# A change to a kernel

A Trainium2 kernel in raw Bass. Each change is traced through the code before it is run; then its result is given, and at the end why.

## The inputs

From the reference program:

~~~python
kernel_name = 'mk_adj_preln_d4_adj_r2_574c8e'
~~~

The reference program's inputs, by name, type and shape:

~~~text
x: float32 [4096, 128]
adj: float32 [4096, 4096]
L0_gnn_W: float32 [128, 128]
L0_gnn_a: float32 [64]
L1_gnn_W_self: float32 [128, 128]
L1_gnn_W_neigh: float32 [128, 128]
L2_gnn_W_msg: float32 [128, 128]
L2_gnn_b_msg: float32 [128]
L2_gnn_W_ih: float32 [384, 128]
L2_gnn_W_hh: float32 [384, 128]
L2_gnn_b_ih: float32 [384]
L2_gnn_b_hh: float32 [384]
L3_gnn_embed: float32 [128, 128]
L3_gnn_layer: float32 [256, 128]
L3_gnn_embed_bias: float32 [128]
L3_gnn_layer_bias: float32 [128]
~~~

## The kernel

This version passes the check below. Parts that the changes do not touch are left out, as marked.

~~~python
import concourse.bass as bass
from concourse import mybir
from contextlib import ExitStack
P = 128
N = 4096
D = 128
NT = N // P
TG = 4
NG = NT // TG
GW = TG * P
HEADS = 4
HD = D // HEADS
SPLIT = 1024.0
EPS_LN = 1e-5
EPS_BALL = 1e-7
MAX_TANH = 1.0 - 1e-6
SERIES_BELOW = 0.25
WIDE_SPREAD = 8.0
PIECE_T = NT // 2
PIECE = PIECE_T * P
NPIECE = 2 * NT
NBUF = 3
DVE_PART = PIECE // 2
ONE_FP8 = float(0x38)
PIECES_STATS, PIECES_PROJ, PIECES_SPLIT, PIECES_MAIN = 1, 1, 1, 5
HI = D + HEADS + 1
LO = D + HEADS
OPW = HI + LO
CHUNKS = N // GW
TURNS_START, TURNS_ROWS, TURNS_MASK, TURNS_LOGITS, TURNS_OUT, TURNS_OPERAND = 3, 11, 3, 3, 4, 7
TURNS_HEAD = 4 + TURNS_LOGITS * CHUNKS + 5 + TURNS_OUT * CHUNKS + 1
TURNS_TILE = TURNS_MASK * CHUNKS + HEADS * TURNS_HEAD
TURN_ROWS = TURNS_START
TURN_ATTEND = TURN_ROWS + TURNS_ROWS * NT
TURN_OPERAND = TURN_ATTEND + TURNS_TILE * NT
TURN_END = TURN_OPERAND + TURNS_OPERAND * NT
MASKED = 1e9
M_SELF, M_NEIGH, M_MSG, M_HR, M_HZ, M_HN, M_EMB, M_TOP, M_BOT = range(9)
NM = 9
M_IH = NM
N_RAW = (NM + 3) * D
R_EMB, R_LAY = 0, D
R_COL = 2 * D
N_ROWS = R_COL + 8
W_TOP = 4096.0
def build_graph_stack(nc, x_rows, adj_pieces, proj, consts0, matrices, vectors, p1_rows, out_rows):
    fp32, fp16, u8, u32 = mybir.dt.float32, mybir.dt.float16, mybir.dt.uint8, mybir.dt.uint32
    fp8 = mybir.dt.float8e4
    ALU = mybir.AluOpType
    ACT = mybir.ActivationFunctionType
    AX = mybir.AxisListType
    import math
    SCALE = 1.0 / math.sqrt(HD)
    with ExitStack() as ctx:
        def sb(name, shape, dt):
            return ctx.enter_context(nc.sbuf_tensor(name, shape, dt))
        def sem(name):
            return ctx.enter_context(nc.semaphore(name))
        adj = sb("adj", [P, NT, NT, P], u8)
        x = sb("x", [P, NT, D], fp32)
        hs_a = sb("hs_a", [P, NT, 2, D], fp16)
        region_op = sb("region_op", [P, NT * OPW], fp16)
        region_st = sb("region_st", [P, NBUF * PIECE], fp32)
        ident = sb("ident", [P, D], fp32)
# ... lines 65 to 87 left out
        def take_words(n):
            at[0] += n
            return region_st[:, at[0] - n:at[0]]
# ... lines 91 to 95 left out
        def work():
            return take_words(GW)
        aT16, msgT, rT, zT, dT, row16, h3T16, z_rows = [work() for _ in range(8)]
# ... lines 99 to 103 left out
        h3T16 = h3T16.bitcast(fp16).rearrange("p (a n) -> p a n", a=2)
        row16 = row16.bitcast(fp16).rearrange("p (a t d) -> p a t d", a=2, t=TG)
        p1_sb = rowbuf[:, 0:GW]
        p1_in = region_st[:, work0 + 2 * GW:work0 + 4 * GW]
        junk = w[:].rearrange("p t h -> p (t h)")
        junk8 = junk.bitcast(u8)
        b3e, b3l = vec[:, R_EMB:R_EMB + D], vec[:, R_LAY:R_LAY + D]
        b_msg = vec[:, R_COL:R_COL + 1]
        b_ih, b_hh = vec[:, R_COL + 1:R_COL + 4], vec[:, R_COL + 4:R_COL + 7]
        def col4(i):
            return scr[:, 4 * i:4 * i + 4]
        def tiles(v):
            return v.rearrange("p (t d) -> p t d", d=D)
        def tile(v, t):
            return v[:, t * D:(t + 1) * D]
        (NRM, CL, LNP, LNM, PP, SER, MASK, AT, KAP, SSH, SSE, DOT, NE_H, NE_E, NE_Z, N2, TH, ALF, XY, X2, TT,
         NUM, DEN, CA, CB, SSZ, SSA, BETA, SSC, COEF) = range(30)
        dve_junk = small[:, 80:208].bitcast(u8)
        STEPS_2, STEPS_3 = 75, 49
        y2e, y2l, brz, b_hn = scr[:, 128:129], scr[:, 129:130], scr[:, 130:132], scr[:, 132:133]
        top, w_scale, w_unscale = scr[:, 133:142], scr[:, 142:151], scr[:, 151:160]
        w_unsplit = scr[:, 160:169]
# ... lines 126 to 144 left out
        acc = ctx.enter_context(nc.psum_tensor("acc", [P, 8, GW], fp32))
        agg = acc[:, 0:2, :]
        bank = [acc[:, i, :] for i in range(8)]
        tr16 = bank[2].bitcast(fp16).rearrange("p (a n) -> p a n", a=2)
        S = {n: sem(n) for n in (
# ... lines 150 to 154 left out
            "top_ready", "topall_ready", "w16_ready", "odd_ready", "odd_sum", "flag_ready", "turn", "gen_in",
            "pre_tr", "pre_hT", "agg_full", "aThi_ready", "aT_ready", "l1_self", "l1_neigh",
            "msg_full", "msg_ready", "gates_full", "rz_ready", "t_ready", "n_ready", "u_ready", "uT_full",
            "relu_ready", "row16hi_ready", "row16_ready", "ssh_ready", "h3_tr", "h3T_ready", "emb_full", "p1_ready", "p1_out", "p1_in",
            "nrmh_ready", "nrme_ready", "nrmz_ready", "sqe_ready", "sqz_ready", "ln_in", "ln_out", "th_in", "th_out",
            "z_ready", "coef_ready", "zs_ready", "bhi_ready", "norms_full", "ssa_ready", "ssc_ready", "p2_full", "v_ready",
            "x4_ready", "out_done")}
        landing = [sem(f"landing{b}") for b in range(NBUF)]
        block = ctx.enter_context(nc.Block())
        def tile_of(g, t):
            return bass.ds(g * TG + t, 1)
        def group_of(g):
            return bass.ds(g * TG, TG)
        class Steps:
            def __init__(self, eng, s):
                self.eng, self.s, self.base, self.g, self.per, self.k = eng, s, 0, 0, 0, 0
            def loop(self, g, per):
                self.g, self.per, self.k = g, per, 0
            def end(self, trips):
                assert self.k == self.per, (self.k, self.per)
                self.base += trips * self.per
                self.g, self.per, self.k = 0, 0, 0
            def step(self, ins):
                ins.then_inc(self.s, 1)
                self.k += 1
                if not self.per:
                    self.base, self.k = self.base + 1, 0
            def settle(self):
                self.eng.wait_ge(self.s, self.base + self.g * self.per + self.k)
            def link(self, ins):
                self.step(ins)
                self.settle()
# ... lines 187 to 195 left out
            def relay_and_refill(r, n_of, b):
                nxt = (b + 1) % NBUF
                sp.wait_ge(landing[nxt], 16 * r + (32 if nxt == 0 else 16))
                sp.sem_inc(S["landed"], 1)
                sp.wait_ge(S["conv_v"], n_of + 1)
                sp.wait_ge(S["conv_s"], n_of + 1)
                sp.dma_start(stage[:, b, :], adj_pieces[bass.ds(n_of + NBUF, 1)].rearrange("a p n -> p (a n)")
                             if not isinstance(n_of, int) else adj_pieces[n_of + NBUF]).then_inc(landing[b], 16)
# ... lines 204 to 231 left out
            sp.sem_inc(S["p1_out"], 16)
            with sp.Fori(0, NG) as g:
                sp.wait_ge(S["p1_ready"], g + 1)
                sp.dma_start(p1_rows[:, group_of(g), :], tiles(p1_sb)).then_inc(S["p1_out"], 16)
            sp.wait_ge(S["p1_out"], 16 * NG + 16)
            sp.wait_ge(S["uT_full"], NG)
            def fetch_p1(g):
                buf = p1_in[:, bass.ds(g % 2 * GW, GW)] if not isinstance(g, int) else p1_in[:, g % 2 * GW:(g % 2 + 1) * GW]
                sp.dma_start(tiles(buf), p1_rows[:, group_of(g), :]).then_inc(S["p1_in"], 16)
            def store(g):
                sp.wait_ge(S["x4_ready"], g + 1)
                sp.dma_start(out_rows[:, group_of(g), :], x[:, group_of(g), :]).then_inc(S["out_done"], 16)
# ... lines 244 to 254 left out
        def _(dve):
            v = nc.vector
            me = Steps(dve, S["dve_step"])
            def copy(dst, src):
                return v.tensor_scalar(dst, src, 1.0, None, ALU.mult)
            def convert(n):
                dve.wait_ge(S["landed"], n + 1)
                adj_flat = adj[:].rearrange("p i j n -> p (i j n)")
                src = region_st[:, bass.ds((n % NBUF) * PIECE, DVE_PART)]
                v.tensor_scalar(adj_flat[:, bass.ds(n * PIECE, DVE_PART)], src, ONE_FP8, None, ALU.mult).then_inc(S["conv_v"], 1)
            def anchor():
                v.memset(small[:, 50:51], 0.0)
            def statistics(g):
                anchor()
                for t in range(TG):
                    me.step(v.bn_stats(st[:, t, :], x[:, tile_of(g, t), :].rearrange("p a d -> p (a d)")))
                me.settle()
                anchor()
                for t in range(TG):
                    me.step(v.bn_aggr(mv[:, t, :], st[:, t, :]))
                me.settle()
                me.step(copy(mean[:, group_of(g)].rearrange("p (t a) -> p t a", a=1), mv[:, :, 0:1]))
                v.tensor_scalar(rs[:, group_of(g)].rearrange("p (t a) -> p t a", a=1), mv[:, :, 1:2], EPS_LN,
                                1.0 / SPLIT ** 2, ALU.add, ALU.mult).then_inc(S["ve_ready"], 1)
            def normalised(g, dst, steps=True):
                for t in range(TG):
                    last = v.tensor_scalar(dst(t), x[:, tile_of(g, t), :].rearrange("p a d -> p (a d)"),
                                           mean[:, tile_of(g, t)],
                                           rs[:, tile_of(g, t)], ALU.subtract, ALU.mult)
                    if steps and t < TG - 1:
                        me.step(last)
                return last
# ... lines 287 to 305 left out
            def early_rows(g):
                normalised(g, lambda t: xn_early[:, bass.ds(g % 2, 1), t, :].rearrange("p a d -> p (a d)")
                           if not isinstance(g, int) else xn_early[:, g % 2, t, :], steps=False).then_inc(S["xn0_ready"], 1)
# ... lines 309 to 364 left out
            def operand(g, count, xnew, hs):
                dve.wait_ge(S["rs_ready"], g + NG + count + 1)
                normalised(g, lambda t: xnew[:, t, :]).then_inc(S["xnew_ready"], 1)
                dve.wait_ge(S["hi_ready"], g + count + 1)
                dve.wait_ge(S["xnew_ready"], g + count + 1)
                v.scalar_tensor_tensor(hs[:, group_of(g), 1, :], xnew, 0.0, hs[:, group_of(g), 0, :],
                                       ALU.max, ALU.subtract).then_inc(S["hs_ready"], 1)
                dve.wait_ge(S["hs_ready"], g + count + 1)
# ... lines 373 to 379 left out
                def row_of(v3, i):
                    return v3[:, bass.ds(i, 1), :].rearrange("p a d -> p (a d)")
                def tile_statistics(i, at, scale):
                    dve.wait_ge(turn, at)
                    anchor()
                    v.bn_stats(gst, row_of(x, i)).then_inc(turn, 1)
                    dve.wait_ge(turn, at + 1)
                    anchor()
                    v.bn_aggr(gmv, gst).then_inc(turn, 1)
                    dve.wait_ge(turn, at + 2)
                    v.tensor_scalar(grs, gmv[:, 1:2], EPS_LN, scale, ALU.add, ALU.mult).then_inc(turn, 1)
                    dve.wait_ge(turn, at + 4)
                    v.tensor_scalar(gxn, row_of(x, i), gmv[:, 0:1], grs, ALU.subtract, ALU.mult).then_inc(turn, 1)
# ... lines 393 to 495 left out
            def low_aggregate(g, count):
                dve.wait_ge(S["aThi_ready"], g + count + 1)
                src = agg[:, bass.ds((g + count) % 2, 1), :].rearrange("p a n -> p (a n)")
                v.scalar_tensor_tensor(aT16[:, 1, :], src, 1.0 / SPLIT, aT16[:, 0, :], ALU.mult,
                                       ALU.subtract).then_inc(S["aT_ready"], 1)
# ... lines 501 to 514 left out
            C = col4
            def artanh_start(nrm):
                me.step(v.tensor_scalar(C(NRM), nrm, EPS_BALL, None, ALU.max))
                v.tensor_scalar(C(CL), nrm, EPS_BALL, MAX_TANH, ALU.max, ALU.min).then_inc(S["ln_in"], 1)
            def artanh_series(count):
                dve.wait_ge(S["ln_in"], count)
                me.link(v.tensor_tensor(C(PP), C(CL), C(CL), ALU.mult))
                me.step(v.reciprocal(C(KAP), C(NRM)))
                me.link(v.tensor_scalar(C(SER), C(PP), 1.0 / 11, None, ALU.mult))
                for k in (9, 7, 5, 3):
                    me.link(v.scalar_tensor_tensor(C(SER), C(SER), 1.0 / k, C(PP), ALU.add, ALU.mult))
                me.step(v.scalar_tensor_tensor(C(SER), C(SER), 1.0, C(CL), ALU.add, ALU.mult))
                me.step(v.tensor_scalar(C(MASK), C(CL), SERIES_BELOW, None, ALU.is_lt))
            def artanh_finish(dst, count):
                dve.wait_ge(S["ln_out"], count)
                me.link(v.tensor_tensor(C(AT), C(LNP), C(LNM), ALU.subtract))
                me.link(v.scalar_tensor_tensor(C(SER), C(AT), -0.5, C(SER), ALU.mult, ALU.add))
                me.link(v.tensor_tensor(C(SER), C(SER), C(MASK), ALU.mult))
                me.link(v.scalar_tensor_tensor(C(AT), C(AT), 0.5, C(SER), ALU.mult, ALU.add))
                me.link(v.tensor_tensor(dst, C(AT), C(KAP), ALU.mult))
            def dots(e_tiles, bias, scale):
                for t in range(TG):
                    me.step(v.tensor_tensor_reduce(out=tile(dve_junk, t), in0=e_tiles(t), in1=bias, scale=scale,
                                                   scalar=0.0, op0=ALU.mult, op1=ALU.add, accum_out=C(DOT)[:, t:t + 1]))
            def exp_argument(kappa):
                me.link(v.tensor_tensor(C(N2), C(NE_E), kappa, ALU.mult))
                v.tensor_scalar(C(N2), C(N2), EPS_BALL, None, ALU.max).then_inc(S["th_in"], 1)
            def sum_coefficients(kappa, th_count, y2):
                dve.wait_ge(S["th_in"], th_count)
                me.link(v.reciprocal(C(ALF), C(N2)))
                me.link(v.tensor_tensor(C(ALF), C(ALF), kappa, ALU.mult))
                dve.wait_ge(S["th_out"], th_count)
                me.link(v.tensor_tensor(C(ALF), C(ALF), C(TH), ALU.mult))
                me.step(v.tensor_tensor(C(XY), C(ALF), C(DOT), ALU.mult))
                me.link(v.tensor_tensor(C(X2), C(ALF), C(ALF), ALU.mult))
                me.step(v.tensor_scalar(C(TT), C(XY), 2.0, 1.0, ALU.mult, ALU.add))
                me.link(v.tensor_tensor(C(X2), C(X2), C(SSE), ALU.mult))
                me.step(v.scalar_tensor_tensor(C(NUM), C(TT), y2, C(ALF), ALU.add, ALU.mult))
                me.step(v.scalar_tensor_tensor(C(DEN), C(X2), y2, C(TT), ALU.mult, ALU.add))
                me.link(v.tensor_scalar(C(CB), C(X2), -1.0, 1.0, ALU.mult, ALU.add))
                me.link(v.tensor_scalar(C(DEN), C(DEN), EPS_BALL, None, ALU.max))
                me.link(v.reciprocal(C(DEN), C(DEN)))
                me.step(v.tensor_tensor(C(CA), C(NUM), C(DEN), ALU.mult))
                me.link(v.tensor_tensor(C(CB), C(CB), C(DEN), ALU.mult))
            def ball_rows(e_tiles, bias):
                for t in range(TG):
                    me.step(v.tensor_scalar(tile(z_rows, t), e_tiles(t), C(CA)[:, t:t + 1], None, ALU.mult))
                me.settle()
                for t in range(TG):
                    last = v.scalar_tensor_tensor(tile(z_rows, t), bias, C(CB)[:, t:t + 1], tile(z_rows, t), ALU.mult, ALU.add)
                    if t < TG - 1:
                        me.step(last)
                last.then_inc(S["z_ready"], 1)
            def layer2(a, b):
                A, B = a is not None, b is not None
                if A:
                    low_aggregate(a, NG)
                if B:
                    dve.wait_ge(S["sqe_ready"], b + 1)
                    dots(lambda t: tile(bank[3], t), b3e, w_unsplit[:, M_EMB:M_EMB + 1])
                    dve.wait_ge(S["nrmh_ready"], b + 1)
                    artanh_start(C(NE_H))
                    me.step(copy(ssh[:, group_of(b)], C(SSH)))
                    artanh_series(b * 2 + 1)
                    artanh_finish(C(SSC), b * 2 + 1)
                    dve.wait_ge(S["nrme_ready"], b + 1)
                    exp_argument(C(SSC))
                if A:
                    dve.wait_ge(S["gates_full"], a + 1)
                    dve.wait_ge(S["rz_ready"], a + 1)
                    me.link(v.scalar_tensor_tensor(rT, bank[7], b_hn, rT, ALU.add, ALU.mult))
                    v.scalar_tensor_tensor(rT, rT, w_unsplit[:, M_HN:M_HN + 1], bank[6], ALU.mult,
                                           ALU.add).then_inc(S["t_ready"], 1)
                if B:
                    sum_coefficients(C(SSC), b + 1, y2e)
                    me.link(v.tensor_scalar(C(CA), C(CA), w_unsplit[:, M_EMB:M_EMB + 1], None, ALU.mult))
                if A:
                    dve.wait_ge(S["n_ready"], a + 1)
                    me.link(v.scalar_tensor_tensor(dT, hT16[:, 0, :], 1.0 / SPLIT, rT, ALU.mult, ALU.subtract))
                    me.link(v.scalar_tensor_tensor(dT, hT16[:, 1, :], 1.0 / SPLIT, dT, ALU.mult, ALU.add))
                    me.link(v.tensor_tensor(zT, zT, dT, ALU.mult))
                    v.tensor_tensor(zT, zT, rT, ALU.add).then_inc(S["u_ready"], 1)
                if B:
                    ball_rows(lambda t: tile(bank[3], t), b3e)
                if A:
                    dve.wait_ge(S["uT_full"], a + 1)
                    me.link(v.tensor_tensor(x[:, group_of(a), :], x[:, group_of(a), :], tiles(bank[2]), ALU.add))
                    statistics(a)
                if B:
                    dve.wait_ge(S["nrmz_ready"], b + 1)
                    artanh_start(C(NE_Z))
                    artanh_series(b * 2 + 2)
                if A:
                    dve.wait_ge(S["rs_ready"], a + 3 * NG + 1)
                    normalised(a, lambda t: tile(dT, t)).then_inc(S["xnew_ready"], 1)
                if B:
                    artanh_finish(C(BETA), b * 2 + 2)
                    v.tensor_scalar(C(COEF), C(BETA), SPLIT, None, ALU.mult).then_inc(S["coef_ready"], 1)
                if A:
                    dve.wait_ge(S["row16hi_ready"], a + 1)
                    v.tensor_tensor(row16[:, 1, :, :], tiles(dT), row16[:, 0, :, :], ALU.subtract).then_inc(S["row16_ready"], 1)
                if B:
                    dve.wait_ge(S["bhi_ready"], b + 1)
                    v.tensor_tensor(hs_a[:, group_of(b), 1, :], tiles(z_rows), hs_a[:, group_of(b), 0, :],
                                    ALU.subtract).then_inc(S["hs_ready"], 1)
                    dve.wait_ge(S["hs_ready"], b + 2 * NG + 1)
            layer2(0, None)
            with dve.Fori(1, NG) as g:
                me.loop(g - 1, STEPS_2)
                layer2(g, g - 1)
            me.end(NG - 1)
            layer2(None, NG - 1)
            with dve.Fori(0, NG) as g:
                me.loop(g, STEPS_3)
                low_aggregate(g, 2 * NG)
                dve.wait_ge(S["norms_full"], g + 1)
                copy(C(SSA), bank[5][:, 0:TG]).then_inc(S["ssa_ready"], 1)
                dve.wait_ge(S["nrmh_ready"], g + NG + 1)
                v.tensor_scalar(C(N2), C(NE_H), EPS_BALL, None, ALU.max).then_inc(S["th_in"], 1)
                dve.wait_ge(S["th_in"], g * 2 + NG + 1)
                me.link(v.reciprocal(C(BETA), C(N2)))
# ... lines 636 to 639 left out
                me.link(v.tensor_tensor(C(SSC), C(SSC), C(SSA), ALU.mult))
                v.tensor_tensor(C(SSC), C(SSC), ssh[:, group_of(g)], ALU.add).then_inc(S["ssc_ready"], 1)
                dve.wait_ge(S["p1_in"], g * 16 + 16)
                dve.wait_ge(S["p2_full"], g + 1)
                def vrow(t):
                    return tile(dT, t)
# ... lines 646 to 666 left out
        def _(pool):
            q = nc.gpsimd
            def power(dst, src, half):
                return q.tensor_tensor(dst, src, half, ALU.pow)
            pool.wait_ge(S["consts_set"], 1)
            def inverse_deviation(g, count):
                pool.wait_ge(S["ve_ready"], g + count + 1)
                power(rs[:, group_of(g)], rs[:, group_of(g)], mhalf).then_inc(S["rs_ready"], 1)
# ... lines 675 to 688 left out
            pool.wait_ge(S["top_ready"], 1)
            q.partition_all_reduce(topall, top, P, bass.bass_isa.ReduceOp.max).then_inc(S["topall_ready"], 1)
            with pool.Fori(0, NG) as g:
                inverse_deviation(g, 2 * NG)
            def norm_h(g):
                pool.wait_ge(S["ssh_ready"], g + 1)
                power(col4(NE_H), col4(SSH), phalf).then_inc(S["nrmh_ready"], 1)
            def norm_e(g, count):
                pool.wait_ge(S["sqe_ready"], g + count + 1)
                power(col4(NE_E), col4(SSE), phalf).then_inc(S["nrme_ready"], 1)
            def norm_z(g):
                pool.wait_ge(S["sqz_ready"], g + 1)
                power(col4(NE_Z), col4(SSZ), phalf).then_inc(S["nrmz_ready"], 1)
            inverse_deviation(0, 3 * NG)
            norm_h(0)
            with pool.Fori(1, NG) as g:
                norm_e(g - 1, 0)
                norm_z(g - 1)
                inverse_deviation(g, 3 * NG)
                norm_h(g)
            norm_e(NG - 1, 0)
            norm_z(NG - 1)
            with pool.Fori(0, NG) as g:
                pool.wait_ge(S["ssa_ready"], g + 1)
                power(col4(NE_H), col4(SSA), phalf).then_inc(S["nrmh_ready"], 1)
                pool.wait_ge(S["ssc_ready"], g + 1)
                power(col4(NE_Z), col4(SSC), phalf).then_inc(S["nrmz_ready"], 1)
                norm_e(g, NG)
        @block.scalar
        def _(act):
            a = nc.scalar
            def convert(n):
                act.wait_ge(S["landed"], n + 1)
                adj_flat = adj[:].rearrange("p i j n -> p (i j n)")
                a.activation(adj_flat[:, bass.ds(n * PIECE + DVE_PART, PIECE - DVE_PART)],
                             region_st[:, bass.ds((n % NBUF) * PIECE + DVE_PART, PIECE - DVE_PART)], ACT.Copy,
                             scale=ONE_FP8).then_inc(S["conv_s"], 1)
            def relu_rows_T(g):
                act.wait_ge(S["tr0_full"], g + 1)
                dst = hT_early[:, bass.ds(g % 2, 1), :].rearrange("p a n -> p (a n)") if not isinstance(g, int) else hT_early[:, g % 2, :]
                a.activation(dst, bank[4], ACT.Relu, scale=1.0 / SPLIT).then_inc(S["hT0_ready"], 1)
            def projections(g):
                act.wait_ge(S["xp_full"], g + 1)
                for half in range(2):
                    b = bank[5 + half][:, 0:2 * (D + HEADS)].rearrange("p (t c) -> p t c", c=D + HEADS)
                    a.activation(xp[:, bass.ds(g * TG + 2 * half, 2), :], b[:, :, 0:D], ACT.Copy)
                    last = a.activation(w[:, bass.ds(g * TG + 2 * half, 2), :], b[:, :, D:D + HEADS], ACT.Copy)
                last.then_inc(S["xp_read"], 1)
# ... lines 737 to 756 left out
            def high_part(g, cnt, src, hs, func):
                act.wait_ge(S["xnew_ready"], g + cnt + 1)
                a.activation(hs[:, group_of(g), 0, :], src, func).then_inc(S["hi_ready"], 1)
# ... lines 760 to 764 left out
            def own_rows_T(g, cnt):
                act.wait_ge(S["pre_tr"], g + cnt + 1)
                a.activation(hT16, tr16, ACT.Copy).then_inc(S["pre_hT"], 1)
            def high_aggregate(g, cnt, square):
                act.wait_ge(S["agg_full"], g + cnt + 1)
                src = agg[:, bass.ds((g + cnt) % 2, 1), :].rearrange("p a n -> p (a n)")
                if square:
                    a.activation(msgT, src, ACT.Square, scale=1.0 / SPLIT)
                a.activation(aT16[:, 0, :], src, ACT.Copy, scale=1.0 / SPLIT).then_inc(S["aThi_ready"], 1)
            def square_sums(src, sums, scale=1.0):
                for t in range(TG):
                    last = a.activation(tile(junk8, t), src(t), ACT.Square, scale=scale, accum_out=sums[:, t:t + 1])
                return last
            def logarithms(n):
                act.wait_ge(S["ln_in"], n)
                a.activation(col4(LNP), col4(CL), ACT.Ln, bias=1.0)
                a.activation(col4(LNM), col4(CL), ACT.Ln, bias=1.0, scale=-1.0).then_inc(S["ln_out"], 1)
            def tanh_of(n):
                act.wait_ge(S["th_in"], n)
                a.activation(col4(TH), col4(N2), ACT.Tanh).then_inc(S["th_out"], 1)
            act.wait_ge(S["flag_ready"], 1)
            general = act.value_load(flag, min_val=0, max_val=1)
            with act.If(general > 0):
                with act.Fori(0, NT) as i:
                    for h in range(HEADS):
                        k = CHUNKS * TURNS_MASK + h * TURNS_HEAD + 4 + CHUNKS * TURNS_LOGITS + 2
                        act.wait_ge(S["turn"], i * TURNS_TILE + (TURN_ATTEND + k))
                        a.activation(logits, logits, ACT.Exp, bias=gmax, accum_out=gden).then_inc(S["turn"], 1)
                act.wait_ge(S["turn"], TURN_END + 1)
            with act.Fori(0, NG) as g:
                own_rows_T(g, 0)
                high_aggregate(g, 0, False)
                high_part(g, NG, tiles(dT), hs_b, ACT.Relu)
            def layer2(c, b):
                A, B = c is not None, b is not None
                if B:
                    act.wait_ge(S["emb_full"], b + 1)
                    act.wait_ge(S["p1_out"], b * 16 + 16)
                    a.activation(p1_sb, bank[4], ACT.Copy, scale=w_unsplit[:, M_TOP:M_TOP + 1]).then_inc(S["p1_ready"], 1)
                    square_sums(lambda t: tile(bank[3], t), col4(SSE), w_unsplit[:, M_EMB:M_EMB + 1]).then_inc(S["sqe_ready"], 1)
                if A:
                    own_rows_T(c, NG)
                    high_aggregate(c, NG, False)
                if B:
                    logarithms(b * 2 + 1)
                if A:
                    act.wait_ge(S["msg_full"], c + 1)
                    a.activation(msgT, bank[6], ACT.Relu, bias=b_msg, scale=w_unscale[:, M_MSG:M_MSG + 1]).then_inc(S["msg_ready"], 1)
                    act.wait_ge(S["gates_full"], c + 1)
                    a.activation(rT, bank[4], ACT.Sigmoid, bias=brz[:, 0:1], scale=w_unsplit[:, M_HR:M_HR + 1])
                    a.activation(zT, bank[5], ACT.Sigmoid, bias=brz[:, 1:2], scale=w_unsplit[:, M_HZ:M_HZ + 1]).then_inc(S["rz_ready"], 1)
                if B:
                    tanh_of(b + 1)
                if A:
                    act.wait_ge(S["t_ready"], c + 1)
                    a.activation(rT, rT, ACT.Tanh, bias=b_ih[:, 2:3]).then_inc(S["n_ready"], 1)
                if B:
                    act.wait_ge(S["z_ready"], b + 1)
                    square_sums(lambda t: tile(z_rows, t), col4(SSZ)).then_inc(S["sqz_ready"], 1)
                if A:
                    act.wait_ge(S["xnew_ready"], c + 2 * NG + 1)
                    a.activation(dT, dT, ACT.Relu).then_inc(S["relu_ready"], 1)
                    act.wait_ge(S["relu_ready"], c + 1)
                    a.activation(row16[:, 0, :, :], tiles(dT), ACT.Copy).then_inc(S["row16hi_ready"], 1)
                    square_sums(lambda t: tile(dT, t), col4(SSH), 1.0 / SPLIT).then_inc(S["ssh_ready"], 1)
                if B:
                    logarithms(b * 2 + 2)
                    act.wait_ge(S["coef_ready"], b + 1)
                    act.wait_ge(S["sqz_ready"], b + 1)
                    for t in range(TG):
                        r = tile(z_rows, t)
                        last = a.activation(r, r, ACT.Copy, scale=col4(COEF)[:, t:t + 1])
                    last.then_inc(S["zs_ready"], 1)
                    act.wait_ge(S["zs_ready"], b + 1)
                    a.activation(hs_a[:, group_of(b), 0, :], tiles(z_rows), ACT.Copy).then_inc(S["bhi_ready"], 1)
                if A:
                    act.wait_ge(S["h3_tr"], c + 1)
                    a.activation(h3T16, tr16, ACT.Copy).then_inc(S["h3T_ready"], 1)
            act.wait_ge(S["w16_ready"], 1)
            layer2(0, None)
            with act.Fori(1, NG) as g:
                layer2(g, g - 1)
            layer2(None, NG - 1)
            with act.Fori(0, NG) as g:
                high_aggregate(g, 2 * NG, True)
                tanh_of(g * 2 + NG + 1)
                act.wait_ge(S["v_ready"], g + 1)
                square_sums(lambda t: tile(dT, t), col4(SSE)).then_inc(S["sqe_ready"], 1)
                logarithms(g + 2 * NG + 1)
                tanh_of(g * 2 + NG + 2)
        @block.tensor
        def _(pe):
            mm = nc.tensor.matmul
            adj8 = adj[:].bitcast(fp8)
            def transposes(src, dst):
                for t in range(TG):
                    last = nc.tensor.transpose(dst[:, t * D:(t + 1) * D], src(t), ident[:])
                return last
            def per_tile(srcT, weights, dst):
                for t in range(TG):
                    last = mm(dst[:, t * D:(t + 1) * D], srcT[:, t * D:(t + 1) * D], weights, start=True, stop=True)
                return last
# ... lines 867 to 894 left out
            def split_transposes(src):
                for part in range(2):
                    for t in range(TG):
                        last = nc.tensor.transpose(tr16[:, part, t * D:(t + 1) * D], src(part, t), ident16[:])
                return last
            def rows_times(srcT, m, dst):
                for t in range(TG):
                    for part, other in ((0, 0), (0, 1), (1, 0)):
                        last = mm(tile(dst, t), srcT[:, part, t * D:(t + 1) * D], w16[:, other, m, :],
                                  start=(part + other == 0), stop=(part == 1))
                return last
            def matrix_times(m, srcT, dst, stop=True):
                for other, part in ((0, 0), (0, 1), (1, 0)):
                    last = mm(dst, w16[:, other, m, :], srcT[:, part, :], start=(part + other == 0), stop=(stop and other == 1))
                return last
            def own_transposes(s):
                c = s % NG
                if s == 0:
                    pe.wait_ge(S["w16_ready"], 1)
                hs = hs_a if s < NG else hs_b
                if s >= NG + 1:
                    pe.wait_ge(S["h3T_ready"], s - NG)
                split_transposes(lambda part, t: hs[:, c * TG + t, part, :]).then_inc(S["pre_tr"], 1)
            def own_self(s):
                pe.wait_ge(S["pre_hT"], s + 1)
                if s:
                    pe.wait_ge(S["xnew_ready"], s + NG)
                else:
                    pe.wait_ge(S["w16_ready"], 1)
                rows_times(hT16, M_SELF, bank[4]).then_inc(S["l1_self"], 1)
            def neighbours(s):
                pe.wait_ge(S["aT_ready"], s + 1)
                rows_times(aT16, M_NEIGH, bank[3]).then_inc(S["l1_neigh"], 1)
            def hidden_gates(s):
                pe.wait_ge(S["pre_hT"], s + 1)
                if s > NG:
                    pe.wait_ge(S["p1_ready"], s - NG)
                else:
                    pe.wait_ge(S["hs_ready"], 2 * NG)
                matrix_times(M_HR, hT16, bank[4], stop=False)
                matrix_times(M_HZ, hT16, bank[5], stop=False)
                matrix_times(M_HN, hT16, bank[7])
            def message(s):
                pe.wait_ge(S["aT_ready"], s + 1)
                if s > NG:
                    pe.wait_ge(S["t_ready"], s - NG)
                matrix_times(M_MSG, aT16, bank[6]).then_inc(S["msg_full"], 1)
            def message_gates(s):
                pe.wait_ge(S["msg_ready"], s - NG + 1)
                mm(bank[4], tile(w_ih, 0), msgT, start=False, stop=True)
                mm(bank[5], tile(w_ih, 1), msgT, start=False, stop=True)
                mm(bank[6], tile(w_ih, 2), msgT, start=True, stop=True).then_inc(S["gates_full"], 1)
            def update_back(s):
                pe.wait_ge(S["u_ready"], s - NG + 1)
                for t in range(TG):
                    last = nc.tensor.transpose(tile(bank[2], t), tile(zT, t), ident[:])
                last.then_inc(S["uT_full"], 1)
            def new_transposes(s):
                pe.wait_ge(S["row16_ready"], s - NG + 1)
                split_transposes(lambda part, t: row16[:, part, t, :]).then_inc(S["h3_tr"], 1)
            def embed(s):
                pe.wait_ge(S["h3T_ready"], s - NG + 1)
                if s > NG:
                    pe.wait_ge(S["z_ready"], s - NG)
                rows_times(h3T16, M_EMB, bank[3])
                rows_times(h3T16, M_TOP, bank[4]).then_inc(S["emb_full"], 1)
            def norms(s):
                pe.wait_ge(S["aT_ready"], s + 1)
                for t in range(TG):
                    last = mm(bank[5][:, t:t + 1], tile(msgT, t), ones_col, start=True, stop=True)
                last.then_inc(S["norms_full"], 1)
            def bottom(s):
                if s == 2 * NG:
                    pe.wait_ge(S["z_ready"], NG)
                rows_times(aT16, M_BOT, bank[3]).then_inc(S["p2_full"], 1)
            own = {1: {44: own_transposes, 56: own_self}, 2: {58: own_transposes}, 3: {}}
            after = {1: {8: neighbours},
                     2: {3: hidden_gates, 6: message, 10: message_gates, 28: update_back, 46: new_transposes, 54: embed},
                     3: {6: norms, 9: bottom}}
            pe.wait_ge(S["acc_read"], NG)
            pe.wait_ge(S["odd_ready"], 1)
            mm(bank[0][0:1, 0:1], odd, ones_col, start=True, stop=True).then_inc(S["odd_sum"], 1)
            pe.wait_ge(S["flag_ready"], 1)
            general = pe.value_load(flag, min_val=0, max_val=1)
            with pe.If(general > 0):
# ... lines 980 to 982 left out
                with pe.Fori(0, NT) as i:
                    at = i * TURNS_ROWS + TURN_ROWS
                    pe.wait_ge(turn, at + 6)
                    nc.tensor.transpose(bank[0][:, 0:D], gxn, ident[:]).then_inc(turn, 1)
                    pe.wait_ge(turn, at + 9)
                    mm(bank[1][:, 0:D], tile(pT, 0), gw[:, 0:D], start=True, stop=True).then_inc(turn, 1)
                with pe.Fori(0, NT) as i:
# ... lines 990 to 995 left out
                    for h in range(HEADS):
# ... lines 997 to 1004 left out
                        for c in range(CHUNKS):
                            pe.wait_ge(turn, at + (k + c * TURNS_OUT))
                            transposes(lambda t: logits[:, (c * TG + t) * P:(c * TG + t + 1) * P], bank[3]).then_inc(turn, 1)
                            pe.wait_ge(turn, at + (k + c * TURNS_OUT + 2))
                            for t in range(TG):
# ... lines 1010 to 1013 left out
            for s in range(3 * NG):
# ... lines 1015 to 1019 left out
                for k in range(2 * NT):
                    jt, part = k // 2, k % 2
                    if k and s and k in after[(s - 1) // NG + 1]:
                        after[(s - 1) // NG + 1][k](s - 1)
                    if k in own[layer]:
                        own[layer][k](s)
                    if c == 0 and jt % TG == 0 and part == 0:
                        pe.wait_ge(S["hs_ready"], (layer - 1) * NG + jt // TG + 1)
                    last = mm(dst, hs[:, jt, part, :], adj8[:, c * TG:(c + 1) * TG, jt, :],
                              start=(k == 0), stop=(k == 2 * NT - 1))
# ... lines 1030 to 1032 left out
def kernel(**inputs):
# ... lines 1034 to 1058 left out
    args = [nc.dram_tensor(k, a.shape, _mybir.dt.from_np(a.dtype), kind="ExternalInput").ap() for k, a in arrays.items()]
    p1 = nc.dram_tensor("p1_rows", (P, NT, D), _mybir.dt.float32, kind="Internal").ap()
    out = nc.dram_tensor("out_rows", (P, NT, D), _mybir.dt.float32, kind="ExternalOutput").ap()
# ... lines 1062 to 1065 left out
~~~

## The check

Each version is built for the chip and then run in the instruction-level simulator with its race detector on. The run must end, and the outputs must be finite and agree with the reference within bounds. A version can fail by a data race, a semaphore race, a deadlock, NaN or inf, wrong values, a read of memory that it has not written, or a refusal by the build. The simulator fills memory that was never written with NaN and refuses most reads of bytes that still belong to an earlier tile.

## Change 1, to the kernel above

~~~diff
--- before.py
+++ after.py
@@ -119,7 +119,7 @@
         (NRM, CL, LNP, LNM, PP, SER, MASK, AT, KAP, SSH, SSE, DOT, NE_H, NE_E, NE_Z, N2, TH, ALF, XY, X2, TT,
          NUM, DEN, CA, CB, SSZ, SSA, BETA, SSC, COEF) = range(30)
         dve_junk = small[:, 80:208].bitcast(u8)
-        STEPS_2, STEPS_3 = 75, 49
+        STEPS_2, STEPS_3 = 74, 49
         y2e, y2l, brz, b_hn = scr[:, 128:129], scr[:, 129:130], scr[:, 130:132], scr[:, 132:133]
         top, w_scale, w_unscale = scr[:, 133:142], scr[:, 142:151], scr[:, 151:160]
         w_unsplit = scr[:, 160:169]
@@ -155,7 +155,7 @@
             "top_ready", "topall_ready", "w16_ready", "odd_ready", "odd_sum", "flag_ready", "turn", "gen_in",
             "pre_tr", "pre_hT", "agg_full", "aThi_ready", "aT_ready", "l1_self", "l1_neigh",
             "msg_full", "msg_ready", "gates_full", "rz_ready", "t_ready", "n_ready", "u_ready", "uT_full",
-            "relu_ready", "row16hi_ready", "row16_ready", "ssh_ready", "h3_tr", "h3T_ready", "emb_full", "p1_ready", "p1_out", "p1_in",
+            "relu_ready", "row16hi_ready", "row16_ready", "ssh_ready", "x3_ready", "h3_tr", "h3T_ready", "emb_full", "p1_ready", "p1_out", "p1_in",
             "nrmh_ready", "nrme_ready", "nrmz_ready", "sqe_ready", "sqz_ready", "ln_in", "ln_out", "th_in", "th_out",
             "z_ready", "coef_ready", "zs_ready", "bhi_ready", "norms_full", "ssa_ready", "ssc_ready", "p2_full", "v_ready",
             "x4_ready", "out_done")}
@@ -565,65 +565,70 @@
                     if t < TG - 1:
                         me.step(last)
                 last.then_inc(S["z_ready"], 1)
-            def layer2(a, b):
-                A, B = a is not None, b is not None
+            def layer2(a, b, c):
+                A, B, E = a is not None, b is not None, c is not None
                 if A:
                     low_aggregate(a, NG)
                 if B:
-                    dve.wait_ge(S["sqe_ready"], b + 1)
-                    dots(lambda t: tile(bank[3], t), b3e, w_unsplit[:, M_EMB:M_EMB + 1])
+                    dve.wait_ge(S["row16hi_ready"], b + 1)
+                    v.scalar_tensor_tensor(row16[:, 1, :, :], tiles(dT), 0.0, row16[:, 0, :, :], ALU.max,
+                                           ALU.subtract).then_inc(S["row16_ready"], 1)
+                if E:
+                    dve.wait_ge(S["nrmz_ready"], c + 1)
+                    artanh_start(C(NE_Z))
+                    artanh_series(c * 2 + 2)
+                    artanh_finish(C(BETA), c * 2 + 2)
+                    v.tensor_scalar(C(COEF), C(BETA), SPLIT, None, ALU.mult).then_inc(S["coef_ready"], 1)
+                if B:
                     dve.wait_ge(S["nrmh_ready"], b + 1)
                     artanh_start(C(NE_H))
                     me.step(copy(ssh[:, group_of(b)], C(SSH)))
                     artanh_series(b * 2 + 1)
+                if E:
+                    dve.wait_ge(S["bhi_ready"], c + 1)
+                    v.tensor_tensor(hs_a[:, group_of(c), 1, :], tiles(z_rows), hs_a[:, group_of(c), 0, :],
+                                    ALU.subtract).then_inc(S["hs_ready"], 1)
+                if B:
                     artanh_finish(C(SSC), b * 2 + 1)
-                    dve.wait_ge(S["nrme_ready"], b + 1)
-                    exp_argument(C(SSC))
                 if A:
                     dve.wait_ge(S["gates_full"], a + 1)
                     dve.wait_ge(S["rz_ready"], a + 1)
                     me.link(v.scalar_tensor_tensor(rT, bank[7], b_hn, rT, ALU.add, ALU.mult))
                     v.scalar_tensor_tensor(rT, rT, w_unsplit[:, M_HN:M_HN + 1], bank[6], ALU.mult,
                                            ALU.add).then_inc(S["t_ready"], 1)
-                if B:
-                    sum_coefficients(C(SSC), b + 1, y2e)
-                    me.link(v.tensor_scalar(C(CA), C(CA), w_unsplit[:, M_EMB:M_EMB + 1], None, ALU.mult))
-                if A:
                     dve.wait_ge(S["n_ready"], a + 1)
                     me.link(v.scalar_tensor_tensor(dT, hT16[:, 0, :], 1.0 / SPLIT, rT, ALU.mult, ALU.subtract))
                     me.link(v.scalar_tensor_tensor(dT, hT16[:, 1, :], 1.0 / SPLIT, dT, ALU.mult, ALU.add))
                     me.link(v.tensor_tensor(zT, zT, dT, ALU.mult))
                     v.tensor_tensor(zT, zT, rT, ALU.add).then_inc(S["u_ready"], 1)
                 if B:
-                    ball_rows(lambda t: tile(bank[3], t), b3e)
+                    dve.wait_ge(S["sqe_ready"], b + 1)
+                    dots(lambda t: tile(bank[3], t), b3e, w_unsplit[:, M_EMB:M_EMB + 1])
+                    dve.wait_ge(S["nrme_ready"], b + 1)
+                    exp_argument(C(SSC))
                 if A:
                     dve.wait_ge(S["uT_full"], a + 1)
-                    me.link(v.tensor_tensor(x[:, group_of(a), :], x[:, group_of(a), :], tiles(bank[2]), ALU.add))
+                    v.tensor_tensor(x[:, group_of(a), :], x[:, group_of(a), :], tiles(bank[7]), ALU.add).then_inc(S["x3_ready"], 1)
+                    dve.wait_ge(S["x3_ready"], a + 1)
                     statistics(a)
                 if B:
-                    dve.wait_ge(S["nrmz_ready"], b + 1)
-                    artanh_start(C(NE_Z))
-                    artanh_series(b * 2 + 2)
+                    sum_coefficients(C(SSC), b + 1, y2e)
+                    me.link(v.tensor_scalar(C(CA), C(CA), w_unsplit[:, M_EMB:M_EMB + 1], None, ALU.mult))
                 if A:
                     dve.wait_ge(S["rs_ready"], a + 3 * NG + 1)
                     normalised(a, lambda t: tile(dT, t)).then_inc(S["xnew_ready"], 1)
+                if E:
+                    dve.wait_ge(S["hs_ready"], c + 2 * NG + 1)
                 if B:
-                    artanh_finish(C(BETA), b * 2 + 2)
-                    v.tensor_scalar(C(COEF), C(BETA), SPLIT, None, ALU.mult).then_inc(S["coef_ready"], 1)
-                if A:
-                    dve.wait_ge(S["row16hi_ready"], a + 1)
-                    v.tensor_tensor(row16[:, 1, :, :], tiles(dT), row16[:, 0, :, :], ALU.subtract).then_inc(S["row16_ready"], 1)
-                if B:
-                    dve.wait_ge(S["bhi_ready"], b + 1)
-                    v.tensor_tensor(hs_a[:, group_of(b), 1, :], tiles(z_rows), hs_a[:, group_of(b), 0, :],
-                                    ALU.subtract).then_inc(S["hs_ready"], 1)
-                    dve.wait_ge(S["hs_ready"], b + 2 * NG + 1)
-            layer2(0, None)
-            with dve.Fori(1, NG) as g:
-                me.loop(g - 1, STEPS_2)
-                layer2(g, g - 1)
-            me.end(NG - 1)
-            layer2(None, NG - 1)
+                    ball_rows(lambda t: tile(bank[3], t), b3e)
+            layer2(0, None, None)
+            layer2(1, 0, None)
+            with dve.Fori(2, NG) as g:
+                me.loop(g - 2, STEPS_2)
+                layer2(g, g - 1, g - 2)
+            me.end(NG - 2)
+            layer2(None, NG - 1, NG - 2)
+            layer2(None, None, NG - 1)
             with dve.Fori(0, NG) as g:
                 me.loop(g, STEPS_3)
                 low_aggregate(g, 2 * NG)
@@ -700,12 +705,12 @@
                 pool.wait_ge(S["sqz_ready"], g + 1)
                 power(col4(NE_Z), col4(SSZ), phalf).then_inc(S["nrmz_ready"], 1)
             inverse_deviation(0, 3 * NG)
-            norm_h(0)
             with pool.Fori(1, NG) as g:
+                norm_h(g - 1)
                 norm_e(g - 1, 0)
+                inverse_deviation(g, 3 * NG)
                 norm_z(g - 1)
-                inverse_deviation(g, 3 * NG)
-                norm_h(g)
+            norm_h(NG - 1)
             norm_e(NG - 1, 0)
             norm_z(NG - 1)
             with pool.Fori(0, NG) as g:
@@ -795,56 +800,60 @@
                 own_rows_T(g, 0)
                 high_aggregate(g, 0, False)
                 high_part(g, NG, tiles(dT), hs_b, ACT.Relu)
-            def layer2(c, b):
-                A, B = c is not None, b is not None
+            def layer2(s, b, c):
+                A, B, E = s is not None, b is not None, c is not None
+                if A:
+                    if not (isinstance(s, int) and s == 0):
+                        act.wait_ge(S["u_ready"], s)
+                    own_rows_T(s, NG)
+                    high_aggregate(s, NG, False)
                 if B:
-                    act.wait_ge(S["emb_full"], b + 1)
-                    act.wait_ge(S["p1_out"], b * 16 + 16)
-                    a.activation(p1_sb, bank[4], ACT.Copy, scale=w_unsplit[:, M_TOP:M_TOP + 1]).then_inc(S["p1_ready"], 1)
-                    square_sums(lambda t: tile(bank[3], t), col4(SSE), w_unsplit[:, M_EMB:M_EMB + 1]).then_inc(S["sqe_ready"], 1)
+                    act.wait_ge(S["xnew_ready"], b + 2 * NG + 1)
+                    a.activation(row16[:, 0, :, :], tiles(dT), ACT.Relu).then_inc(S["row16hi_ready"], 1)
+                    act.wait_ge(S["row16_ready"], b + 1)
+                    a.activation(dT, dT, ACT.Relu).then_inc(S["relu_ready"], 1)
+                    act.wait_ge(S["relu_ready"], b + 1)
+                    square_sums(lambda t: tile(dT, t), col4(SSH), 1.0 / SPLIT).then_inc(S["ssh_ready"], 1)
                 if A:
-                    own_rows_T(c, NG)
-                    high_aggregate(c, NG, False)
+                    act.wait_ge(S["msg_full"], s + 1)
+                    a.activation(msgT, bank[6], ACT.Relu, bias=b_msg, scale=w_unscale[:, M_MSG:M_MSG + 1]).then_inc(S["msg_ready"], 1)
+                if E:
+                    logarithms(c * 2 + 2)
                 if B:
-                    logarithms(b * 2 + 1)
-                if A:
-                    act.wait_ge(S["msg_full"], c + 1)
-                    a.activation(msgT, bank[6], ACT.Relu, bias=b_msg, scale=w_unscale[:, M_MSG:M_MSG + 1]).then_inc(S["msg_ready"], 1)
-                    act.wait_ge(S["gates_full"], c + 1)
-                    a.activation(rT, bank[4], ACT.Sigmoid, bias=brz[:, 0:1], scale=w_unsplit[:, M_HR:M_HR + 1])
-                    a.activation(zT, bank[5], ACT.Sigmoid, bias=brz[:, 1:2], scale=w_unsplit[:, M_HZ:M_HZ + 1]).then_inc(S["rz_ready"], 1)
-                if B:
-                    tanh_of(b + 1)
-                if A:
-                    act.wait_ge(S["t_ready"], c + 1)
-                    a.activation(rT, rT, ACT.Tanh, bias=b_ih[:, 2:3]).then_inc(S["n_ready"], 1)
-                if B:
-                    act.wait_ge(S["z_ready"], b + 1)
-                    square_sums(lambda t: tile(z_rows, t), col4(SSZ)).then_inc(S["sqz_ready"], 1)
-                if A:
-                    act.wait_ge(S["xnew_ready"], c + 2 * NG + 1)
-                    a.activation(dT, dT, ACT.Relu).then_inc(S["relu_ready"], 1)
-                    act.wait_ge(S["relu_ready"], c + 1)
-                    a.activation(row16[:, 0, :, :], tiles(dT), ACT.Copy).then_inc(S["row16hi_ready"], 1)
-                    square_sums(lambda t: tile(dT, t), col4(SSH), 1.0 / SPLIT).then_inc(S["ssh_ready"], 1)
-                if B:
-                    logarithms(b * 2 + 2)
-                    act.wait_ge(S["coef_ready"], b + 1)
-                    act.wait_ge(S["sqz_ready"], b + 1)
+                    act.wait_ge(S["h3_tr"], b + 1)
+                    a.activation(h3T16, tr16, ACT.Copy).then_inc(S["h3T_ready"], 1)
+                if E:
+                    act.wait_ge(S["coef_ready"], c + 1)
+                    act.wait_ge(S["sqz_ready"], c + 1)
                     for t in range(TG):
                         r = tile(z_rows, t)
                         last = a.activation(r, r, ACT.Copy, scale=col4(COEF)[:, t:t + 1])
                     last.then_inc(S["zs_ready"], 1)
-                    act.wait_ge(S["zs_ready"], b + 1)
-                    a.activation(hs_a[:, group_of(b), 0, :], tiles(z_rows), ACT.Copy).then_inc(S["bhi_ready"], 1)
+                    act.wait_ge(S["zs_ready"], c + 1)
+                    a.activation(hs_a[:, group_of(c), 0, :], tiles(z_rows), ACT.Copy).then_inc(S["bhi_ready"], 1)
+                if B:
+                    logarithms(b * 2 + 1)
                 if A:
-                    act.wait_ge(S["h3_tr"], c + 1)
-                    a.activation(h3T16, tr16, ACT.Copy).then_inc(S["h3T_ready"], 1)
+                    act.wait_ge(S["gates_full"], s + 1)
+                    a.activation(rT, bank[4], ACT.Sigmoid, bias=brz[:, 0:1], scale=w_unsplit[:, M_HR:M_HR + 1])
+                    a.activation(zT, bank[5], ACT.Sigmoid, bias=brz[:, 1:2], scale=w_unsplit[:, M_HZ:M_HZ + 1]).then_inc(S["rz_ready"], 1)
+                    act.wait_ge(S["t_ready"], s + 1)
+                    a.activation(rT, rT, ACT.Tanh, bias=b_ih[:, 2:3]).then_inc(S["n_ready"], 1)
+                if B:
+                    act.wait_ge(S["emb_full"], b + 1)
+                    square_sums(lambda t: tile(bank[3], t), col4(SSE), w_unsplit[:, M_EMB:M_EMB + 1]).then_inc(S["sqe_ready"], 1)
+                    act.wait_ge(S["p1_out"], b * 16 + 16)
+                    a.activation(p1_sb, bank[4], ACT.Copy, scale=w_unsplit[:, M_TOP:M_TOP + 1]).then_inc(S["p1_ready"], 1)
+                    tanh_of(b + 1)
+                    act.wait_ge(S["z_ready"], b + 1)
+                    square_sums(lambda t: tile(z_rows, t), col4(SSZ)).then_inc(S["sqz_ready"], 1)
             act.wait_ge(S["w16_ready"], 1)
-            layer2(0, None)
-            with act.Fori(1, NG) as g:
-                layer2(g, g - 1)
-            layer2(None, NG - 1)
+            layer2(0, None, None)
+            layer2(1, 0, None)
+            with act.Fori(2, NG) as g:
+                layer2(g, g - 1, g - 2)
+            layer2(None, NG - 1, NG - 2)
+            layer2(None, None, NG - 1)
             with act.Fori(0, NG) as g:
                 high_aggregate(g, 2 * NG, True)
                 tanh_of(g * 2 + NG + 1)
@@ -912,8 +921,6 @@
                 if s == 0:
                     pe.wait_ge(S["w16_ready"], 1)
                 hs = hs_a if s < NG else hs_b
-                if s >= NG + 1:
-                    pe.wait_ge(S["h3T_ready"], s - NG)
                 split_transposes(lambda part, t: hs[:, c * TG + t, part, :]).then_inc(S["pre_tr"], 1)
             def own_self(s):
                 pe.wait_ge(S["pre_hT"], s + 1)
@@ -928,7 +935,10 @@
             def hidden_gates(s):
                 pe.wait_ge(S["pre_hT"], s + 1)
                 if s > NG:
-                    pe.wait_ge(S["p1_ready"], s - NG)
+                    pe.wait_ge(S["rz_ready"], s - NG)
+                    pe.wait_ge(S["x3_ready"], s - NG)
+                    if s > NG + 1:
+                        pe.wait_ge(S["p1_ready"], s - NG - 1)
                 else:
                     pe.wait_ge(S["hs_ready"], 2 * NG)
                 matrix_times(M_HR, hT16, bank[4], stop=False)
@@ -947,7 +957,7 @@
             def update_back(s):
                 pe.wait_ge(S["u_ready"], s - NG + 1)
                 for t in range(TG):
-                    last = nc.tensor.transpose(tile(bank[2], t), tile(zT, t), ident[:])
+                    last = nc.tensor.transpose(tile(bank[7], t), tile(zT, t), ident[:])
                 last.then_inc(S["uT_full"], 1)
             def new_transposes(s):
                 pe.wait_ge(S["row16_ready"], s - NG + 1)
@@ -956,6 +966,9 @@
                 pe.wait_ge(S["h3T_ready"], s - NG + 1)
                 if s > NG:
                     pe.wait_ge(S["z_ready"], s - NG)
+                    pe.wait_ge(S["p1_ready"], s - NG)
+                if s + 1 < 2 * NG:
+                    pe.wait_ge(S["rz_ready"], s - NG + 2)
                 rows_times(h3T16, M_EMB, bank[3])
                 rows_times(h3T16, M_TOP, bank[4]).then_inc(S["emb_full"], 1)
             def norms(s):
@@ -969,8 +982,10 @@
                 rows_times(aT16, M_BOT, bank[3]).then_inc(S["p2_full"], 1)
             own = {1: {44: own_transposes, 56: own_self}, 2: {58: own_transposes}, 3: {}}
             after = {1: {8: neighbours},
-                     2: {3: hidden_gates, 6: message, 10: message_gates, 28: update_back, 46: new_transposes, 54: embed},
+                     2: {1: hidden_gates, 8: message, 15: message_gates, 44: update_back},
                      3: {6: norms, 9: bottom}}
+            late = {11: new_transposes, 28: embed}
+            final = {46: new_transposes, 47: embed}
             pe.wait_ge(S["acc_read"], NG)
             pe.wait_ge(S["odd_ready"], 1)
             mm(bank[0][0:1, 0:1], odd, ones_col, start=True, stop=True).then_inc(S["odd_sum"], 1)
@@ -1021,6 +1036,10 @@
                     jt, part = k // 2, k % 2
                     if k and s and k in after[(s - 1) // NG + 1]:
                         after[(s - 1) // NG + 1][k](s - 1)
+                    if k in late and NG <= s - 2 < 2 * NG - 1:
+                        late[k](s - 2)
+                    if k in final and s == 2 * NG:
+                        final[k](s - 1)
                     if k in own[layer]:
                         own[layer][k](s)
                     if c == 0 and jt % TG == 0 and part == 0:
~~~

### Trace

1. Hunks, in order.
 - `STEPS_2` goes from 75 to 74. Semaphore `x3_ready` is new.
 - DVE `layer2(a, b, c)`: the tail of group c (`NE_Z`, `COEF`, `hs_a`) moves one call later. `row16` low is formed with `max`. The residual add reads bank 7 and increments `x3_ready`. Two calls are peeled in front and two behind, and the loop runs 2..NG.
 - Pool: `norm_h(g - 1)`, `norm_e(g - 1)`, inverse deviation g, `norm_z(g - 1)`.
 - ACT `layer2(s, b, c)` is reordered, with a `u_ready` wait before `own_rows_T`.
 - PE: `own_transposes` loses its `h3T_ready` wait. `hidden_gates` waits on `rz_ready`, `x3_ready` and `p1_ready`. `update_back` moves from bank 2 to bank 7. `embed` gains `p1_ready` and `rz_ready`. The slots change, with `late` at 11 and 28 and `final` at 46 and 47.

2. Step count, loop body.
 - A: the rT link 1, dT 2, zT 1, statistics 4+4+1, `normalised` 3, which is 16.
 - B: start 1, ssh copy 1, series 9, finish 5, dots 4, `exp_argument` 1, `sum_coefficients` 14, CA 1, `ball_rows` 4+3, which is 43.
 - E: 1+9+5, which is 15.
 - The sum is 74. The old link on x became `x3_ready`, so 75-1 agrees. `me.loop(g - 2, …)` and `me.end(NG - 2)` match six trips, and the peeled calls count statically.

3. Do the shared counters keep their order? For `ln_in`, call (1,0,None) gives 1; (2,1,0) gives 2 for E, then 3 for B; (None,7,6) gives 14 and 15; (None,None,7) gives 16. The waits `c * 2 + 2` and `b * 2 + 1` ask for exactly these, and ACT issues its logarithms E first, then B. Layer 3 starts at 2*NG+1 = 17. `th_in` has one increment per b, as before.

4. Scratch columns. E's `artanh_finish` ends in a settled link before B's `artanh_start` rewrites NRM and CL. ACT rewrites LNP only after `ln_in` 2b+1, which follows E's finish. COEF(c) is read by ACT before `sqz_ready` of b = c+1, and the next COEF needs `nrmz_ready` after that. SSE(b) is written only after ACT waited for `z_ready` of b-1, when DVE had read the old value. BETA and SSC are separate columns.

5. dT and row16. ACT writes `row16` hi from dT with Relu, and DVE then reads raw dT: `tiles(dT), 0.0, row16[:, 0, :, :], ALU.max, ALU.subtract`. Could ACT's in-place Relu overtake that read? `act.wait_ge(S["row16_ready"], b + 1)` closes it, and the value is max(dT,0)-hi. DVE overwrites dT only after `n_ready`, which ACT issues after `square_sums(dT)`. The operation is legal: `operand` has the same form, in SBUF. row16 is reused only after ACT passed `h3_tr` of the previous group.

6. z_rows. `ball_rows(b)` overwrites z_rows while E of c = b-1 still needs it. ACT's scaling and copy end in `bhi_ready`, which DVE waits for, and DVE also waits `hs_ready` at `c + 2 * NG + 1` before `ball_rows`.

7. Bank 2. Does the removed `h3T_ready` wait leave `own_transposes(s)` free to overwrite tr16? In sweep s, `new_transposes(s-2)` stands at k=11, and `embed(s-2)` at k=28 waits `h3T_ready` for the same group, before k=58. For s=9 there is no late pair; the last tr16 reader is the copy of `own_transposes(8)`, and `hidden_gates(8)` at k=1 waits `pre_hT` 9. In sweep 16, k=46 follows k=28, whose wait covers group 6. Closed.

8. Bank 7. `hidden_gates(s)` writes HN, DVE reads it before `u_ready`, `update_back` waits `u_ready`, and DVE reads again after `uT_full` and raises `x3_ready`. The next `hidden_gates` waits `x3_ready` s-NG: at s=9 that is 1, group 0. Closed.

9. Banks 3, 4, 5 and 6. Bank 4 holds gates from k=1 to the sigmoid, then the TOP product. `embed(s-1)` at k=28 waits `rz_ready` s-NG+1, the gates of the same sweep. The next `hidden_gates(s+1)` waits `p1_ready` s-NG, that embed's copy. No write falls into bank 4 between k=1 and k=15. `embed(15)` skips the rz wait, but `p1_ready` 7 follows `embed(14)`, which waited rz 8. Bank 3 is freed by `z_ready` and by `p1_ready`, issued after ACT's `square_sums`. Bank 5 is guarded by `rz_ready`, bank 6 by `t_ready` and `msg_ready`. The Trainium skill's PSUM page makes any same-bank overlap of two engines an error; every pair here has a semaphore.

10. hT16, rT, zT and aT16 on ACT. `u_ready` s comes before `own_rows_T`, so DVE has read hT16 and rT of s-1, and PE's use ended at `gates_full`. zT is read by `update_back(s-1)`. ACT rewrites it after `xnew_ready` of b = s-1, which follows `uT_full`. aT16 and msgT are rewritten after ACT passed `msg_full` and `gates_full`.

11. Deadlock, middle sweep 12 (a=3, b=2, c=1).
 - k=1 needs `pre_hT` 12, ACT's first item after `u_ready` 3, whose producer already ran. k=8 needs `aT_ready`, DVE's first item.
 - ACT raises `row16hi`, DVE `row16_ready`, then ACT `ssh`. k=11 can therefore run, and ACT's `h3_tr` wait ends.
 - E: DVE raises `coef`, ACT `bhi`, DVE `hs_ready`.
 - k=15 yields `gates_full`; rz, t and n follow, then k=28, then sqe, nrme, tanh. k=44 yields `uT_full`, then statistics, rs, `ball_rows`, sqz.
 - Pool meets ssh, sqe, ve, sqz in exactly its listed order.

12. Deadlock at the boundary, sweep 16, where `c == 0` waits for hs. Group 5 at k=40 comes from call (7,6,5), which needs k=11 only. Group 6 at k=48 comes from (None,7,6), which needs `uT_full` 8 (k=44) and ACT past `h3_tr` 8 (k=46). Group 7 at k=56 needs `embed(15)` at k=47. Each producer precedes its consumer on PE. `late` stops at s-2 = 14 and `final` takes 15 once, so `emb_full` reaches 8.

13. SP's p1 fetch reuses the rT and zT space. It waits `uT_full` NG and all `p1_out`, and no later call touches either. In layer 3 msgT, dT and bank 5 are taken after `aT_ready` 17, behind every earlier reader. The agg reuse waits (lines 1015-1019) are left out; agg readers keep their order, so nothing is judged there.

14. Forecast. No fault was found. The riskiest new accesses are the TOP product in bank 4 beside the next group's gates, closed by `pe.wait_ge(S["rz_ready"], s - NG + 2)` and the `p1_ready` waits, and the tail in sweep 16, closed by slots 44, 46 and 47 standing before k=48 and 56. A pass is expected.

Verdict before the run: it passes the check (chance of passing: 88 in 100).

### Result

The version passed the check.

## Why change 1 passed

A near version deadlocked:

~~~text
DeadlockException: Deadlock detected!
simulate(): machine quiescent with 38 timeline(s) still parked — deadlock:
  core 0 I-2411: parked on SemWait { wait: SyncWait { sync_type: semaphore, id: 181, ant_name: Some("bhi_ready"), wait_mode: sem_ge_imm, wait_value: Some(7), wait_reg: None }, receive_overhead_ns: 7 }
  core 0 I-2857: parked on SemWait { wait: SyncWait { sync_type: semaphore, id: 172, ant_name: Some("sqe_ready"), wait_mode: sem_ge_imm, wait_value: Some(8), wait_reg: None }, receive_overhead_ns: 35 }
[cut]
~~~

From that version to this one:

~~~diff
--- before.py
+++ after.py
@@ -986,5 +986,5 @@
                      3: {6: norms, 9: bottom}}
             late = {11: new_transposes, 28: embed}
-            final = {50: new_transposes, 52: embed}
+            final = {46: new_transposes, 47: embed}
             pe.wait_ge(S["acc_read"], NG)
             pe.wait_ge(S["odd_ready"], 1)
~~~

The tightest place is sweep s = 16. There `c == 0`, so PE waits before jt = 24 (k = 48) for `hs_ready` 2 * 8 + 6 + 1 = 23, the value raised by group 6.

Group 6's operand is finished in `layer2(None, NG - 1, NG - 2)`, where DVE first waits `bhi_ready` 7. On ACT, that copy stands behind `act.wait_ge(S["h3_tr"], b + 1)` with b = 7. That is `h3_tr` 8, which only `new_transposes(15)` raises. So `new_transposes(15)` must be issued before the `hs_ready` wait at k = 48. `final = {46: new_transposes, 47: embed}` does so, after `update_back` at 44. `embed(15)` at 47 also precedes k = 56, where group 7 is needed.

In the near version the slots were 50 and 52. PE would stop at k = 48, ACT at `h3_tr` 8 and DVE at `bhi_ready` 7, the first parked wait printed. The second, `sqe_ready` 8, is likely Pool's `norm_e(NG - 1)`: `emb_full` 8 never came. The message prints neither the PE nor the ACT wait; they follow from the code. Slot 52 lies before 56, so the fault is slot 50.

The rule comes from the code: on an in-order queue, a producer must be issued before a wait that depends on it. That the near order would hang a chip is not run.

The trace in hindsight. The forecast was right. Step 12 decided it, with slots 44, 46 and 47 set against waits at 48 and 56; the near run confirms the 48 edge.

Step 12 is false in "needs k=11 only": ACT's copy for group 5 also follows `msg_full` 8, raised at k = 8, which PE issues earlier. Step 13 is false in "msgT, dT and bank 5 are taken after `aT_ready` 17": `high_aggregate` squares into msgT after `agg_full` 17, before `aThi_ready`; ACT's earlier `gates_full` 8 wait protects it. Step 9 is too broad in "any same-bank overlap of two engines an error": the page sets the error per bank and 32-partition quadrant, and accesses to different quadrants of one bank ran clean there; the semaphores named in that step stand either way.

Step 13's placement of the p1 buffers rests partly on left-out lines, and its agg reuse wholly; the pass settles both for the simulator. The recount of 16 + 43 + 15 = 74 holds.

To carry over. When work is delayed by a sweep on an in-order engine, check the last sweep's drain: each delayed producer's slot must stand before the first slot whose wait, followed through the other engines' program order, needs it.
